# A change to a kernel

A Trainium2 kernel in raw Bass. Each change is traced through the code before it is run; then its result is given, and at the end why.

## The inputs

From the reference program:

~~~python
kernel_name = 'mk_vit_tower_cls_d2_tok_img768_r4_66144b'
~~~

The reference program's inputs, by name, type and shape:

~~~text
x: float32 [32, 3, 64, 64]
cls_tok: float32 [1, 1, 192]
L0_tok_W: float32 [192, 768]
L0_tok_b: float32 [192]
L0_attn_w_qkv: float32 [192, 576]
L0_attn_b_qkv: float32 [576]
L0_attn_w_l: float32 [12, 12]
L0_attn_b_l: float32 [12]
L0_attn_w_w: float32 [12, 12]
L0_attn_b_w: float32 [12]
L0_attn_w_proj: float32 [192, 192]
L0_attn_b_proj: float32 [192]
L0_ffn_norm_scale: float32 [192]
L0_ffn_gate_w: float32 [16, 192]
L0_ffn_gate_b: float32 [16]
L0_ffn_mlp1_w: float32 [16, 768, 192]
L0_ffn_mlp1_b: float32 [16, 768]
L0_ffn_mlp2_w: float32 [16, 192, 384]
L0_ffn_mlp2_b: float32 [16, 192]
L1_attn_Wb: float32 [192, 192]
L1_attn_bb: float32 [192]
L1_attn_Wd: float32 [192, 1]
L1_attn_bd: float32 [1]
L1_attn_Wi: float32 [192, 192]
L1_attn_bi: float32 [192]
L1_attn_gamma: float32 [192]
L1_attn_beta: float32 [192]
L1_ffn_router_w: float32 [192, 8]
L1_ffn_wi: float32 [8, 192, 768]
L1_ffn_wo: float32 [8, 768, 192]
~~~

## The kernel

This version passes the check below. Parts that the changes do not touch are left out, as marked.

~~~python
import math
from contextlib import ExitStack
import concourse.bass as bass
from concourse import mybir
F32 = mybir.dt.float32
F32R = mybir.dt.float32r
BF16 = mybir.dt.bfloat16
I32 = mybir.dt.int32
ALU = mybir.AluOpType
ACT = mybir.ActivationFunctionType
AX_X = mybir.AxisListType.X
IMAGES, PATCHES, DIM = 32, 16, 192
SEQ = PATCHES + 1
TOKENS = IMAGES * SEQ
IMG_TILE = 7
TILE = IMG_TILE * SEQ
NTILES = -(-IMAGES // IMG_TILE)
# ... lines 18 to 23 stand in the diff
HEADS, HDIM = 12, 16
HG = HEADS // 2
HROWS = HG * SEQ
HD = HG * HDIM
E0, F0, TOPK = 16, 384, 4
# ... lines 29 to 32 left out
C0, C1 = F0 // 128, F1 // 128
W1C = 768
W2C0, W2C1 = C0 * DIM, C1 * DIM
NBLK = DIM // 3
LIMIT = 7.0
EPS = 1e-5
PI = 3.14159265358979
TWO_PI_HI = 6.28125
TWO_PI_LO = 2 * PI - TWO_PI_HI
MAGIC = 12582912.0
def layout(blocks):
    at, out = 0, {}
# ... lines 45 to 55 left out
RW, RW_COLS = layout([
    ("ones", 128), ("bv", DIM), ("bw", HEADS * SEQ), ("b2", DIM)])
def build(nc, xp, tokw, rows, pk1, pk2, w0, w1, out):
    ctx = ExitStack()
    with ctx:
        def sb(name, shape, dt=F32, stack=ctx):
            return stack.enter_context(nc.sbuf_tensor(name, shape, dt))
# ... lines 63 to 69 stand in the diff
        xw = sb("xw", [128, NTILES, DIM])
        xt = sb("xt", [128, 2, TOKENS])
        stats = sb("stats", [128, NTILES, 6])
        mv = sb("mv", [128, NTILES, 2])
# ... lines 74 to 79 stand in the diff
        gmax = sb("gmax", [128, NTILES])
        gsum = sb("gsum", [128, NTILES])
        grec = sb("grec", [128, NTILES])
        gexp = sb("gexp", [128, NTILES, E0])
# ... lines 84 to 86 left out
        same = [sb(f"same{k}", [128, NTILES, E0]) for k in range(2)]
# ... lines 88 to 92 left out
        eps_col, half_pi_col = eps_t[:, 0:1], hpi_t[:, 0:1]
        comb_t = sb("comb_t", [16, TOKENS])
# ... lines 95 to 113 left out
        raw1 = [sb(f"raw1_{k}", [128, 2 * W1C]) for k in range(2)]
        raw2 = [sb(f"raw2_{k}", [128, W2C1]) for k in range(2)]
        w1_hi = [sb(f"w1_hi{k}", [128, 2 * W1C], F32R) for k in range(2)]
        w1_lo = [sb(f"w1_lo{k}", [128, 2 * W1C], F32R) for k in range(2)]
# ... lines 118 to 135 left out
        abd = [sb(f"abd{k}", [128, HEADS, TILE], stack=early) for k in range(3)]
        qd = sb("qd", [128, 2, IMAGES, HROWS], stack=early)
        early.close()
# ... lines 139 to 162 stand in the diff
        hid_lo = [sb(f"hid_lo{k}", [128, C0, TOKENS], F32R, stack=late) for k in range(2)]
        w2_hi = [sb(f"w2_hi{k}", [128, 2 * W2C1], F32R, stack=late) for k in range(2)]
        lin = sb("lin", [128, C0, TOKENS], stack=late)
        gact = sb("gact", [128, C0, TOKENS], stack=late)
        comb_bc = sb("comb_bc", [128, E0, TOKENS], stack=late)
        late.close()
        last = ExitStack()
# ... lines 170 to 172 left out
        xsrt = sb("xsrt", [128, 3, TOKENS + HALF], F32R, stack=last)
# ... lines 174 to 177 left out
        acc = gact
        rows_dram = nc.dram_tensor("rows_dram", (TOKENS, ROW), F32).ap()
        comb_dram = nc.dram_tensor("comb_dram", (E0, TOKENS), F32).ap()
        ps = ctx.enter_context(nc.psum_tensor("ps", [128, 8, 512], F32))
# ... lines 182 to 184 left out
        def p2(name, r=128):
            a, n = PK2[name]
            return pk2_sb[0:r, a:a + n]
# ... lines 188 to 191 left out
        def rw(name, r=1):
            a, n = RW[name]
            return rows_sb[0:r, a:a + n]
        def tile_cols(i):
            return slice(TILE * i, TILE * i + ROWS[i])
        tokw_in, rows_in, pk1_in, pk2_in, ident_in = (sem(n) for n in ("tokw_in", "rows_in", "pk1_in", "pk2_in", "ident_in"))
        xp_in = [sem(f"xp_in{i}") for i in range(NTILES)]
        cleared = sem("cleared")
        tok_mm, dve_step = sem("tok_mm"), sem("dve_step")
        ln = [dict(mean=sem(f"ln{k}_mean"), sd=sem(f"ln{k}_sd"), xn=sem(f"ln{k}_xn")) for k in range(5)]
        tr = [dict(mm=sem(f"tr{k}_mm"), act=sem(f"tr{k}_act"), dve=sem(f"tr{k}_dve")) for k in range(5)]
        qk_mm, q_ready, k_ready, v_mm, v_ready = (sem(n) for n in ("qk_mm", "q_ready", "k_ready", "v_mm", "v_ready"))
        qd_ready, sc_mm, sco_ready, mixes_ready, lg_mm, lg_ready = (sem(n) for n in (
            "qd_ready", "sc_mm", "sco_ready", "mixes_ready", "lg_mm", "lg_ready"))
        lg_shift, exp_ready, prob_ready = (sem(n) for n in ("lg_shift", "exp_ready", "prob_ready"))
        mix_mm, abd_ready, abd_act, proj_mm = (
            sem(n) for n in ("mix_mm", "abd_ready", "abd_act", "proj_mm"))
        rms_sd, rms_rs, scaled_ready, t_ready = (sem(n) for n in ("rms_sd", "rms_rs", "scaled_ready", "t_ready"))
        wq_split, p2_split, v_out, qkv_in, bv_in = (sem(n) for n in ("wq_split", "p2_split", "v_out", "qkv_in", "bv_in"))
        rt = [dict(mm=sem(f"rt{k}_mm"), shift=sem(f"rt{k}_shift"), exp=sem(f"rt{k}_exp")) for k in range(2)]
# ... lines 212 to 218 stand in the diff
               for k, names in enumerate((
                   ("w1_hi", "w1_lo", "w2_hi", "w2_lo", "up", "gact", "lin", "scaled", "clamp", "aval", "hid_hi", "hid_lo", "down"),
                   ("w1_hi", "w1_lo", "w2_hi", "w2_lo", "up", "hid_hi", "hid_lo", "down", "y_act", "y_dve")))]
        wall_mm, bvec_ready, dec_ready, inj_ready = (sem(n) for n in ("wall_mm", "bvec_ready", "dec_ready", "inj_ready"))
# ... lines 223 to 235 stand in the diff
        UP_BANKS = (0, 1, 2, 6)
        Y_BANKS = ((4, 5), (3, 7))
        FINAL_BANKS = (0, 1, 2, 6, 3)
# ... lines 239 to 245 stand in the diff
        ATTEND_BANKS = (0, 1, 2, 3, 4)
        PROJ_BANKS = (5, 6, 7, 0, 1)
        TURN_BANKS = {0: (0, 1, 2, 3, 4), 2: (2, 3, 4, 5, 6), 3: (1, 2, 3, 4, 5), 4: (5, 6, 7, 0, 1)}
        QKV_AT = slice(PK1["wqkv_a"][0], PK1["wqkv_b"][0] + 3 * DIM)
        QKV_TAIL = slice(PK1["wqkv_b"][0], QKV_AT.stop)
# ... lines 251 to 267 left out
        def _(sp):
            sp.dma_start(tokw_sb[:], tokw.rearrange("p (c d) -> p c d", d=DIM)).then_inc(tokw_in, 16)
            for i in range(NTILES):
                cols = slice(PIXC * TILE * i, PIXC * (TILE * i + ROWS[i]))
                sp.dma_start(xp_sb[:, cols], xp[:, cols]).then_inc(xp_in[i], 16)
            sp.dma_start(pk1_sb[:, QKV_AT.start:QKV_TAIL.start], pk1[:, QKV_AT.start:QKV_TAIL.start]).then_inc(qkv_in, 16)
            for half in (slice(0, KB), slice(KB, 128)):
# ... lines 275 to 281 stand in the diff
            for half in (slice(0, KB), slice(KB, 128)):
                sp.dma_start(pk2_sb[half, SPLIT2_TAIL], pk2[0:KB, SPLIT2_TAIL]).then_inc(pk2_in, 16)
            def load1(layer, dram, e, k):
                sp.dma_start(raw1[k][:], dram[bass.ds(e, 1), :, 0:2 * W1C].rearrange("a p c -> (a p) c"))\
                  .then_inc(layer["s"]["raw1"][k], 16)
# ... lines 287 to 323 left out
        def _(act):
            act.dma_start(ident[:], pk1[:, 0:128]).then_inc(ident_in, 16)
            def root(k, i):
                r = ROWS[i]
                act.wait_ge(ln[k]["mean"], i + 1)
                if k == 0 and i == 0:
                    act.wait_ge(cleared, CLEARED)
                act.activation(sd[0:r, i:i + 1], mv[0:r, i, 1:2], ACT.Sqrt, bias=eps_t[0:r, :]).then_inc(ln[k]["sd"], 1)
            def high_turned(k, i):
                act.wait_ge(tr[k]["mm"], i + 1)
                act.activation(xs[:, :, tile_cols(i)], ps[:, TURN_BANKS[k][i], 0:256].rearrange("p (c t) -> p c t", c=2)
                               [:, :, 0:ROWS[i]], ACT.Copy).then_inc(tr[k]["act"], 1)
# ... lines 336 to 441 left out
            def period0(p, k, pair, age, has_up, has_next):
# ... lines 443 to 484 left out
                if has_up:
# ... lines 486 to 489 left out
                    if age == 0:
                        gated(2)
                        split_w2_whole()
                        high(0, p, age > 0)
                    else:
                        high(0, p, age > 0)
                        gated(2)
# ... lines 497 to 504 stand in the diff
                    high_turned(3, i - 2)
            high_turned(3, 3)
            high_turned(3, 4)
            def wall_out(func, dst, n, half):
                bank, a = 2 * (n // 2) + half, 64 * (n % 2)
                act.wait_ge(wall_mm, bank // 2 + 1)
                return act.activation(dst, ps[a:a + 64, bank, 0:HALF], func, bias=p2("ball")[a:a + 64, n:n + 1])
# ... lines 512 to 553 stand in the diff
                act.activation(xcat[0:r, i, 0:DIM], xn[0:r, i, :], ACT.Copy).then_inc(cat_hi, 1)
            exps(1, E1)
            act.wait_ge(count_mm, 1)
            act.activation(counts[:], ps[0:E1 * NTILES, COUNT_BANK, 0:128], ACT.Copy).then_inc(count_out, 1)
            def sorted_out(half, c):
                act.wait_ge(sort_mm, half + 1)
# ... lines 560 to 583 left out
            def y_out(b):
                s = moe[1]
                to = 0 if b == 0 else act.value_load(offs[0:1, b:b + 1], min_val=0, max_val=TOKENS)
# ... lines 587 to 610 left out
        def _(pool):
            pool.memset(eps_t[:], EPS).then_inc(cleared, 1)
            pool.memset(eps2_t[:], EPS * EPS).then_inc(cleared, 1)
            pool.memset(hpi_t[:], PI / 2).then_inc(cleared, 1)
# ... lines 615 to 620 stand in the diff
            pool.iota(at_row[:], [[1, TOKENS]], base=0, channel_multiplier=0, allow_small_or_imprecise_dtypes=True)\
                .then_inc(pool_step, 1)
# ... lines 623 to 655 left out
            pool.dma_start(comb_dram[:, :], comb_t[:]).then_inc(comb_out, 16)
            pool.wait_ge(comb_out, 16)
            for n, (a, b) in enumerate(((1, 2), (2, 4), (4, E0))):
                pool.dma_start(comb_bc[:, a:b, :], comb_dram[a:b, :].rearrange("e t -> (e t)").partition_broadcast(128)
                               .rearrange("p (e t) -> p e t", t=TOKENS)).then_inc(comb_in[n], 16)
# ... lines 661 to 674 stand in the diff
                                        h[0:r, i, :], None).then_inc(rows_out, 16)
            pool.wait_ge(rows_out, 16 * NTILES)
            n = len(SORTED) - 1
            pool.dma_start(hsrt[:, 0:n, :], rows_dram[0:128 * n, :].rearrange("(c p) d -> p c d", p=128)).then_inc(hs_in, 16)
            pool.dma_start(hsrt[0:SORTED[n], n, :], rows_dram[128 * n:TOKENS, :]).then_inc(hs_in, 16)
# ... lines 680 to 685 left out
        def _(dve):
            own = [0]
            def mark(ins):
                own[0] += 1
                ins.then_inc(dve_step, 1)
            def then(ins):
                mark(ins)
                dve.wait_ge(dve_step, own[0])
            def row_stats(k, src, i):
                s, r = ln[k], ROWS[i]
                then(dve.bn_stats(stats[0:r, i, :], src[0:r, i, 0:DIM]))
                dve.bn_aggr(mv[0:r, i, :], stats[0:r, i, :]).then_inc(s["mean"], 1)
# ... lines 698 to 704 left out
            def low_turned(k, i):
                r, bank, cols = ROWS[i], TURN_BANKS[k][i], tile_cols(i)
                dve.wait_ge(tr[k]["act"], i + 1)
                dve.tensor_tensor(xa_lo[:, cols], ps[:, bank, 0:r], xs[:, 0, cols].bitcast(F32), ALU.subtract)\
                   .then_inc(tr[k]["dve"], 1)
                dve.tensor_tensor(xs[64:128, 1, cols], ps[64:128, bank, 128:128 + r], xs[64:128, 1, cols].bitcast(F32),
                                  ALU.subtract).then_inc(tr[k]["dve"], 1)
            def layer_norm(k, t, src, opened):
                for i in range(NTILES):
                    opened(i)
                    row_stats(k, src, i)
                    if i >= 1:
                        normalized(k, src, i - 1)
                    if i >= 3:
                        low_turned(t, i - 3)
                normalized(k, src, NTILES - 1)
                for i in range(2, NTILES):
                    low_turned(t, i)
# ... lines 723 to 842 left out
                dve.scalar_tensor_tensor(xw[0:r, i, :], h[0:r, i, 0:DIM], mv[0:r, i, 0:1], p2("scale", r), ALU.subtract, ALU.mult)\
# ... lines 844 to 881 left out
            def period0(p, k, pair, age, has_up, has_next):
# ... lines 883 to 906 left out
                def low_w1_half(n):
                    a, to = n * W1C, moe[0 if has_next else 1]
                    dve.wait_ge(s["up"], 6 * p)
                    dve.wait_ge(to["w1_hi"], (2 * p + 2 if has_next else 2 * (1 - k)) + n + 1)
                    dve.tensor_tensor(w1_lo[1 - k][:, a:a + W1C], raw1[1 - k][:, a:a + W1C],
                                      w1_hi[1 - k][:, a:a + W1C].bitcast(F32), ALU.subtract).then_inc(to["w1_lo"], 1)
# ... lines 913 to 948 left out
                if has_up:
                    scaled(0, p)
                    low_w1_half(0)
# ... lines 952 to 960 stand in the diff
                    clamp(1, p)
                    value(1, p)
                    low(0, p, True)
            logits()
# ... lines 965 to 1059 stand in the diff
                    dve.tensor_tensor(xcat[0:r, i, to], xn[0:r, i, of], xcat[0:r, i, of].bitcast(F32), ALU.subtract)\
                       .then_inc(cat_lo, 1)
            each = [128, NTILES, E1]
            g, x, v = gl[:, :, 0:E1], gexp[:, :, 0:E1], same[0][:, :, 0:E1]
            dve.wait_ge(rt[1]["mm"], NTILES)
            bank = ps[:, 6, 0:NTILES * E1].rearrange("p (t e) -> p t e", e=E1)
# ... lines 1066 to 1134 left out
            def low_w1_half(b, n):
                s, k, a = moe[1], b % 2, n * W1C
                dve.wait_ge(s["up"], C1 * b - C1)
                dve.wait_ge(s["w1_hi"], 2 * b + n + 1)
                dve.tensor_tensor(w1_lo[k][:, a:a + W1C], raw1[k][:, a:a + W1C], w1_hi[k][:, a:a + W1C].bitcast(F32),
                                  ALU.subtract).then_inc(s["w1_lo"], 1)
# ... lines 1141 to 1169 left out
        def _(pe):
# ... lines 1171 to 1176 left out
            def norm_turned(k, t, i):
                pe.wait_ge(ln[k]["xn"], i + 1)
                turned(t, xn, i)
# ... lines 1180 to 1312 left out
            def up0(p, k, j, age):
                s = moe[0]
                if age or j > 1:
                    pe.wait_ge(s["lin" if j % 2 else "gact"], C0 * p + j // 2)
# ... lines 1317 to 1335 stand in the diff
                  .then_inc(s["down"], 1)
            def combine_rows():
                pe.wait_ge(comb_ready, 1)
                for i, r in enumerate(ROWS):
                    b, c = (0, 128 * i) if i < 4 else (1, 0)
                    pe.transpose(ps[0:E0, b, c:c + r], comb[0:r, i, :], ident[0:r, 0:r]).then_inc(ct_mm, 1)
            def broadcast_first():
                pe.wait_ge(ct_ready, 2)
                for hh in range(2):
# ... lines 1345 to 1350 stand in the diff
                    pe.wait_ge(s["w1_hi"], 2 * p + 2)
                    pe.wait_ge(s["w1_lo"], 2 * p + 2)
                for j in range(6):
                    if has_up:
# ... lines 1355 to 1398 stand in the diff
            slots = E1 * NTILES
            flat = hot[0:TILE].rearrange("p e t -> p (e t)")
            pe.wait_ge(hot_ready, 1)
            pe.matmul(ps[0:slots, COUNT_BANK, 0:128], flat, all_ones[0:TILE, :], start=True, stop=True, skip_group_check=True)\
# ... lines 1403 to 1405 left out
            pe.matmul(ps[0:128, PLACE_BANK, 0:slots], counts[:], later[0:slots, 0:slots], start=False, stop=True,
                      skip_group_check=True).then_inc(place_mm, 1)
            def sort(half):
                for i, r in enumerate(ROWS):
# ... lines 1410 to 1412 left out
                    for c in range(3):
                        ins = pe.matmul(ps[:, SORT_BANKS[half][c], 0:HALF], xcat[0:r, i, 128 * c:128 * c + 128],
                                        pick[0:r, i, half * HALF:(half + 1) * HALF], start=(i == 0), stop=(i == NTILES - 1),
                                        skip_group_check=True)
# ... lines 1417 to 1419 left out
            def up1(b, j, at):
                s, n, k = moe[1], C1 * b + j, b % 2
                x = [xsrt[:, c, at] for c in range(3)]
                hi, lo = w1_hi[k], w1_lo[k]
# ... lines 1424 to 1428 left out
            def down1(b, c):
# ... lines 1430 to 1432 left out
                main, tail, low = w[:, 0:128], w[:, 128:256], w[:, 256:384]
                hi, lo = (t[k][:].rearrange("p c t -> p (c t)")[:, c * HALF:(c + 1) * HALF] for t in (hid_hi, hid_lo))
# ... lines 1435 to 1474 left out
def lay_out(a):
# ... lines 1476 to 1482 left out
    def pack(where, cols, parts, n=128):
        out = np.zeros((n, cols), np.float32)
        for name, (at, width) in where.items():
# ... lines 1486 to 1499 left out
    rows = pack(RW, RW_COLS, {
        "ones": np.ones((1, 128), np.float32), "bv": bqkv[None, 2 * DIM:],
        "bw": np.repeat(a["L0_attn_b_w"], SEQ)[None], "b2": a["L0_ffn_mlp2_b"]}, 16)
# ... lines 1503 to 1505 left out
    at = np.arange(HROWS)
# ... lines 1507 to 1517 left out
    ball = np.concatenate([comps(a["L1_attn_bb"]), np.repeat(a["L1_attn_bd"], NBLK)[None], comps(a["L1_attn_bi"])], axis=1)
    ball = ball.reshape(7, NBLK).T
# ... lines 1520 to 1529 left out
    def expert_blocks(first, second):
        E, C = first.shape[0], second.shape[1] // 128
        tail = first[:, KA:DIM]
# ... lines 1533 to 1552 left out
~~~

## The check

Each version is built for the chip and then run in the instruction-level simulator with its race detector on. The run must end, and the outputs must be finite and agree with the reference within bounds. A version can fail by a data race, a semaphore race, a deadlock, NaN or inf, wrong values, a read of memory that it has not written, or a refusal by the build. The simulator fills memory that was never written with NaN and refuses most reads of bytes that still belong to an earlier tile.

## Change 1, to the kernel above

~~~diff
--- before.py
+++ after.py
@@ -18,6 +18,8 @@
 TILE_IMGS = [min(IMG_TILE, IMAGES - IMG_TILE * i) for i in range(NTILES)]
 ROWS = [n * SEQ for n in TILE_IMGS]
 HALF = TOKENS // 2
+PAD_A = IMAGES // 2 - 2 * IMG_TILE
+PAD_B = IMG_TILE - PAD_A
 KA, KB = 128, DIM - 128
 PIX = 768
 PIXC = PIX // 128
@@ -63,7 +65,7 @@
         def sem(name):
             return ctx.enter_context(nc.semaphore(name))
         pk2_sb = sb("pk2_sb", [128, PK2_COLS])
-        rows_sb = sb("rows_sb", [16, RW_COLS])
+        rows_sb = sb("rows_sb", [16, RW_COLS + KB])
         ident = sb("ident", [128, 128])
         h = sb("h", [128, NTILES, ROW])
         xn = sb("xn", [128, NTILES, DIM])
@@ -74,6 +76,7 @@
         sd = sb("sd", [128, NTILES])
         rstd = sb("rstd", [128, NTILES])
         rstd3 = sb("rstd3", [128, NTILES])
+        xn_off = sb("xn_off", [128, NTILES])
         rms = sb("rms", [128, NTILES])
         rrms = sb("rrms", [128, NTILES])
         gl = sb("gl", [128, NTILES, E0])
@@ -139,24 +142,25 @@
         scan = ExitStack()
         bvec = sb("bvec", [128, 3, HALF], stack=scan)
         bsq = sb("bsq", [128, 3, HALF], stack=scan)
-        bun = sb("bun", [128, 3, HALF], stack=scan)
-        qv = sb("qv", [128, 3, HALF], stack=scan)
-        dq = sb("dq", [128, 3, HALF], stack=scan)
-        wq = sb("wq", [128, 3, HALF], stack=scan)
-        qq = sb("qq", [128, 3, HALF], stack=scan)
-        qx = sb("qx", [128, 3, HALF], stack=scan)
+        cross = sb("cross", [128, 3, HALF], stack=scan)
+        fsq = sb("fsq", [128, 3, HALF], stack=scan)
+        fcross = sb("fcross", [128, 3, HALF], stack=scan)
+        gvec = sb("gvec", [128, 3, HALF], stack=scan)
         dec = sb("dec", [128, HALF], stack=scan)
-        norm = sb("norm", [128, HALF], stack=scan)
-        rnorm = sb("rnorm", [128, HALF], stack=scan)
+        nsq = sb("nsq", [128, HALF], stack=scan)
+        h_norm = sb("h_norm", [128, HALF], stack=scan)
+        rhalf = sb("rhalf", [128, HALF], stack=scan)
         half_ang = sb("half_ang", [128, HALF], stack=scan)
         turns = sb("turns", [128, HALF], stack=scan)
         habs = sb("habs", [128, HALF], stack=scan)
         sin_h = sb("sin_h", [128, HALF], stack=scan)
         cos_h = sb("cos_h", [128, HALF], stack=scan)
+        sinc = sb("sinc", [128, HALF], stack=scan)
+        f_sq = sb("f_sq", [128, HALF], stack=scan)
+        g_of = sb("g_of", [128, HALF], stack=scan)
+        cos_a = sb("cos_a", [128, HALF], stack=scan)
         rmat = sb("rmat", [128, SEQ, 3, 4, IMAGES // 2], stack=scan)
-        hs = sb("hs", [128, SEQ, 4, IMAGES // 2], stack=scan)
-        prod = sb("prod", [128, 3, 4, IMAGES // 2], stack=scan)
-        hz = sb("hz", [128, 3, TOKENS], stack=scan)
+        hs = sb("hs", [128, PAD_A + IMAGES // 2 + PAD_B, SEQ, 3], stack=scan)
         scan.close()
         late = ExitStack()
         hid_hi = [sb(f"hid_hi{k}", [128, C0, TOKENS], F32R, stack=late) for k in range(2)]
@@ -212,7 +216,7 @@
         comb_ready = sem("comb_ready")
         b1_ready, hx_ready, hb_ready = (sem(n) for n in ("b1_ready", "hx_ready", "hb_ready"))
         ct_mm, ct_ready, acc_ready, ot_mm = (sem(n) for n in ("ct_mm", "ct_ready", "acc_ready", "ot_mm"))
-        comb_out, bc_mm = sem("comb_out"), sem("bc_mm")
+        comb_out, bc_mm, acc_tail = sem("comb_out"), sem("bc_mm"), sem("acc_tail")
         comb_in = [sem(f"comb_in{k}") for k in range(3)]
         moe = [dict(raw1=[sem(f"m{k}_raw1_{j}") for j in range(2)], raw2=[sem(f"m{k}_raw2_{j}") for j in range(2)],
                     **{n: sem(f"m{k}_{n}") for n in names})
@@ -223,13 +227,13 @@
         nsq_ready, norm_ready, ang_ready, sin_ready = (
             sem(n) for n in ("nsq_ready", "norm_ready", "ang_ready", "sin_ready"))
         scan_step = [sem(f"scan_step{k}") for k in range(2)]
-        base2_ready, hz_act, hz_dve, ht_mm, ht_ready = (
-            sem(n) for n in ("base2_ready", "hz_act", "hz_dve", "ht_mm", "ht_ready"))
+        base2_ready, ht_mm, ht_first = sem("base2_ready"), sem("ht_mm"), sem("ht_first")
         cat_hi, cat_lo, hot_ready, count_mm, count_out, place_mm, pick_ready, sort_mm, xs_act, xs_dve = (
             sem(n) for n in ("cat_hi", "cat_lo", "hot_ready", "count_mm", "count_out", "place_mm", "pick_ready", "sort_mm",
                              "xs_act", "xs_dve"))
         offs_ready, row_ready, rows_out, hs_in, o_ready, pool_step = (
             sem(n) for n in ("offs_ready", "row_ready", "rows_out", "hs_in", "o_ready", "pool_step"))
+        shift4, habs_ready = sem("shift4"), sem("habs_ready")
         stored = sem("stored")
         SORT_BANKS = ((0, 1, 2), (3, 4, 5))
         COUNT_BANK, PLACE_BANK = 3, 7
@@ -239,7 +243,7 @@
         ACC_BANKS = (0, 1, 2, 3)
         OUT_BANKS = (4, 5, 6, 7, 0)
         QUARTERS = (0, 2, 1, 3)
-        CLEARED = 12
+        CLEARED = 13
         SCORE_BANKS = (5, 6, 7, 0)
         MIXED_BANKS = (1, 2, 3, 4)
         HEADS_BANKS = (5, 6, 7, 3, 4)
@@ -275,7 +279,7 @@
                 sp.dma_start(pk1_sb[half, QKV_TAIL], pk1[0:KB, QKV_TAIL]).then_inc(qkv_in, 16)
             sp.dma_start(pk1_sb[:, QKV_AT.stop:PK1_COLS], pk1[:, QKV_AT.stop:PK1_COLS]).then_inc(pk1_in, 16)
             sp.dma_start(bv_rows[:], rows[0:1, RW["bv"][0]:RW["bv"][0] + DIM].partition_broadcast(128)).then_inc(bv_in, 16)
-            sp.dma_start(rows_sb[:], rows).then_inc(rows_in, 16)
+            sp.dma_start(rows_sb[:, 0:RW_COLS], rows).then_inc(rows_in, 16)
             sp.dma_start(wmix[HROWS:HROWS + 1, 0].rearrange("p g n -> p (g n)"),
                          rows[0:1, RW["bw"][0]:RW["bw"][0] + HEADS * SEQ]).then_inc(rows_in, 16)
             sp.dma_start(pk2_sb[:, 0:SPLIT2_TAIL.start], pk2[:, 0:SPLIT2_TAIL.start]).then_inc(pk2_in, 16)
@@ -497,8 +501,9 @@
                         split_w2_whole()
             exps(0, E0)
             periods(act, E0, period0, 1)
-            act.wait_ge(moe[0]["down"], 6 * E0)
-            act.activation(acc[:, 0, :].rearrange("p (a b) -> p a b", a=2), ps[:, 0:2, 0:HALF], ACT.Copy).then_inc(acc_ready, 1)
+            for hh in range(2):
+                act.wait_ge(moe[0]["down"], 6 * E0 - 1 + hh)
+                act.activation(acc[:, 0, hh * HALF:(hh + 1) * HALF], ps[:, ACC_BANKS[hh], 0:HALF], ACT.Copy).then_inc(acc_ready, 1)
             for i in range(NTILES):
                 root(2, i)
                 if i >= 2:
@@ -512,42 +517,51 @@
             for c in range(3):
                 wall_out(ACT.Identity, bvec[0:64, c, :], c, 0).then_inc(bvec_ready, 1)
             act.wait_ge(nsq_ready, 1)
-            act.activation(norm[:], norm[:], ACT.Sqrt).then_inc(norm_ready, 1)
-            for half in range(2):
-                wall_out(ACT.Sigmoid, dec[64 * half:64 * half + 64, :], 3, half).then_inc(dec_ready, 1)
-            act.wait_ge(ang_ready, 2)
+            act.activation(h_norm[:], nsq[:], ACT.Sqrt, scale=0.25).then_inc(norm_ready, 1)
+            act.wait_ge(ang_ready, 1)
             act.activation(sin_h[:], half_ang[:], ACT.Sin).then_inc(sin_ready, 1)
+            act.activation(habs[:], half_ang[:], ACT.Abs).then_inc(habs_ready, 1)
+            act.wait_ge(habs_ready, 1)
             act.activation(cos_h[:], habs[:], ACT.Sin, scale=-1.0, bias=half_pi_col).then_inc(sin_ready, 1)
+            for hh in range(2):
+                wall_out(ACT.Sigmoid, dec[64 * hh:64 * hh + 64, :], 3, hh).then_inc(dec_ready, 1)
             halves = "p (b t) -> p b t"
-            for half in range(2):
+            for hh in range(2):
                 for c in range(2):
-                    bank, a, o = 4 + half, 64 * c, 64 * half
+                    bank, a, o = 4 + hh, 64 * c, 64 * hh
                     act.wait_ge(wall_mm, bank // 2 + 1)
                     act.activation(rmat[o:o + 64, :, c, 3, :].rearrange("p t b -> p b t"),
                                    ps[a:a + 64, bank, 0:HALF].rearrange(halves, t=SEQ), ACT.Identity,
                                    bias=p2("ball")[a:a + 64, 4 + c:5 + c]).then_inc(inj_ready, 1)
             act.wait_ge(wall_mm, 4)
-            for half in range(2):
-                act.activation(rmat[64 * half:64 * half + 64, :, 2, 3, :].rearrange("p t b -> p b t"),
-                               ps[0:64, 6 + half, 0:HALF].rearrange(halves, t=SEQ), ACT.Identity,
+            for hh in range(2):
+                act.activation(rmat[64 * hh:64 * hh + 64, :, 2, 3, :].rearrange("p t b -> p b t"),
+                               ps[0:64, 6 + hh, 0:HALF].rearrange(halves, t=SEQ), ACT.Identity,
                                bias=p2("ball")[0:64, 6:7]).then_inc(inj_ready, 1)
-            for chain in range(2):
-                act.wait_ge(scan_step[chain], 2 * SEQ - 2)
-            act.wait_ge(hx_ready, NTILES + 1)
-            for c in range(3):
-                act.activation(hz[0:64, c, 0:HALF].rearrange(halves, t=SEQ),
-                               hs[0:64, :, c, :].rearrange("p t b -> p b t"), ACT.Copy).then_inc(hz_act, 1)
-            for i, r in enumerate(ROWS):
-                act.wait_ge(ht_mm, i + 1)
-                act.activation(xw[0:r, i, :].rearrange("p (b c) -> p c b", c=3),
-                               ps[0:r, i, 0:DIM].rearrange("p (c b) -> p c b", c=3), ACT.Copy).then_inc(ht_ready, 1)
-            act.wait_ge(ln[3]["mean"], NTILES)
-            act.activation(sd[:], mv[:, :, 1], ACT.Sqrt, bias=eps_col).then_inc(ln[3]["sd"], 1)
-            for i in range(NTILES):
-                root(4, i)
-                if i >= 2:
-                    high_turned(4, i - 2)
+            def scaled_shifted(i):
+                r = ROWS[i]
+                act.wait_ge(shift4, i + 1)
+                act.activation(xn[0:r, i, :], h[0:r, i, 0:DIM], ACT.Identity, scale=rstd[0:r, i:i + 1], bias=xn_off[0:r, i:i + 1])\
+                   .then_inc(ln[4]["xn"], 1)
+            root(3, 0)
+            root(4, 0)
+            root(3, 1)
+            scaled_shifted(0)
+            root(4, 1)
+            root(3, 2)
+            high_turned(4, 0)
+            scaled_shifted(1)
+            root(4, 2)
+            root(3, 3)
+            high_turned(4, 1)
+            scaled_shifted(2)
+            root(4, 3)
+            root(3, 4)
+            high_turned(4, 2)
+            scaled_shifted(3)
+            root(4, 4)
             high_turned(4, 3)
+            scaled_shifted(4)
             high_turned(4, 4)
             for i, r in enumerate(ROWS):
                 act.wait_ge(ln[4]["xn"], i + 1)
@@ -615,6 +629,7 @@
             pool.memset(h[:], 0.0).then_inc(pool_step, 1)
             pool.wait_ge(pool_step, 1)
             pool.iota(h[:, :, DIM + 1].bitcast(I32), [[TILE, NTILES]], base=0, channel_multiplier=1).then_inc(cleared, 1)
+            pool.memset(rows_sb[:, RW_COLS:], 0.0).then_inc(cleared, 1)
             pool.memset(mv[:], 1.0).then_inc(cleared, 1)
             pool.memset(gl[:], 0.0).then_inc(cleared, 1)
             pool.memset(v_pad[:], 0.0).then_inc(cleared, 1)
@@ -661,14 +676,14 @@
             pool.wait_ge(ln[1]["xn"], NTILES)
             for i, r in enumerate(ROWS):
                 pool.tensor_tensor(h[0:r, i, 0:DIM], h[0:r, i, 0:DIM], xn[0:r, i, :], ALU.add).then_inc(hx_ready, 1)
-            pool.wait_ge(tr[3]["mm"], NTILES)
-            pool.memset(hz[:], 0.0).then_inc(hx_ready, 1)
-            pool.memset(xsrt[:, :, TOKENS:].bitcast(F32), 0.0).then_inc(cleared, 1)
             pool.wait_ge(ln[2]["xn"], NTILES)
             for i, r in enumerate(ROWS):
                 pool.tensor_tensor(h[0:r, i, 0:DIM], h[0:r, i, 0:DIM], xn[0:r, i, :], ALU.add).then_inc(hx_ready, 1)
-                pool.wait_ge(hx_ready, NTILES + 2 + i)
+                pool.wait_ge(hx_ready, NTILES + 1 + i)
                 pool.tensor_tensor(h[0:r, i, 0:DIM], h[0:r, i, 0:DIM], p2("beta", r), ALU.add).then_inc(base2_ready, 1)
+            for chain in range(2):
+                pool.wait_ge(scan_step[chain], 2 * SEQ - 2)
+            pool.memset(xsrt[:, :, TOKENS:].bitcast(F32), 0.0).then_inc(cleared, 1)
             pool.wait_ge(row_ready, 2)
             for i, r in enumerate(ROWS):
                 pool.indirect_dma_start(rows_dram[:, :], bass.IndirectOffsetOnAxis(ap=place_i[0:r, i:i + 1], axis=0),
@@ -952,9 +967,6 @@
                     clamp(0, p)
                     value(0, p)
                 low(2, p - 1, age > 1)
-                if not has_up:
-                    low_w1_half(0)
-                    low_w1_half(1)
                 if has_up:
                     scaled(1, p)
                     low_w1_half(1)
@@ -965,95 +977,137 @@
             largest()
             dve.wait_ge(b1_ready, 2)
             periods(dve, E0, period0, 1)
-            dve.wait_ge(moe[0]["down"], 6 * E0)
-            dve.tensor_copy(acc[:, 1, :].rearrange("p (a b) -> p a b", a=2), ps[:, 2:4, 0:HALF]).then_inc(acc_ready, 1)
+            for hh in range(2):
+                dve.wait_ge(moe[0]["down"], 6 * E0 - 1 + hh)
+                dve.tensor_copy(acc[:, 1, hh * HALF:(hh + 1) * HALF], ps[:, ACC_BANKS[2 + hh], 0:HALF]).then_inc(acc_tail, 1)
             def combined(i):
                 r = ROWS[i]
                 dve.wait_ge(ot_mm, i + 1)
                 dve.wait_ge(hx_ready, i + 1)
                 then(dve.tensor_tensor(h[0:r, i, 0:DIM], ps[0:r, OUT_BANKS[i], 0:DIM], h[0:r, i, 0:DIM], ALU.add))
             layer_norm(2, 3, h, combined)
-            mark(dve.memset(hs[:, :, 3, :], 1.0))
-            for c in range(3):
+            for n in range(2):
+                s, a = moe[1], n * W1C
+                dve.wait_ge(s["w1_hi"], 2 + n + 1)
+                dve.tensor_tensor(w1_lo[1][:, a:a + W1C], raw1[1][:, a:a + W1C], w1_hi[1][:, a:a + W1C].bitcast(F32),
+                                  ALU.subtract).then_inc(s["w1_lo"], 1)
+            mark(dve.memset(hs[:, 0:PAD_A], 0.0))
+            mark(dve.memset(hs[:, PAD_A + IMAGES // 2:], 0.0))
+            def bvec_out(c):
                 bank, a = 2 * (c // 2) + 1, 64 * (c % 2)
                 dve.wait_ge(wall_mm, bank // 2 + 1)
-                dve.tensor_scalar(bvec[64:128, c, :], ps[a:a + 64, bank, 0:HALF], p2("ball")[a:a + 64, c:c + 1], None,
-                                  ALU.add).then_inc(bvec_ready, 1)
-            dve.wait_ge(bvec_ready, 6)
-            then(dve.tensor_tensor(bsq[:], bvec[:], bvec[:], ALU.mult))
-            then(dve.tensor_tensor(norm[:], bsq[:, 0, :], bsq[:, 1, :], ALU.add))
-            dve.tensor_tensor(norm[:], norm[:], bsq[:, 2, :], ALU.add).then_inc(nsq_ready, 1)
+                mark(dve.tensor_scalar(bvec[64:128, c, :], ps[a:a + 64, bank, 0:HALF], p2("ball")[a:a + 64, c:c + 1], None, ALU.add))
+            def square(c):
+                dve.wait_ge(bvec_ready, c + 1)
+                mark(dve.tensor_tensor(bsq[:, 2 - c, :], bvec[:, c, :], bvec[:, c, :], ALU.mult))
+            bvec_out(0)
+            bvec_out(1)
+            dve.wait_ge(dve_step, own[0])
+            square(0)
+            square(1)
+            dve.wait_ge(dve_step, own[0])
+            mark(dve.tensor_tensor(nsq[:], bsq[:, 2, :], bsq[:, 1, :], ALU.add))
+            bvec_out(2)
+            dve.wait_ge(dve_step, own[0])
+            square(2)
+            dve.wait_ge(dve_step, own[0])
+            dve.scalar_tensor_tensor(nsq[:], nsq[:], 1e-16, bsq[:, 0, :], ALU.max, ALU.add).then_inc(nsq_ready, 1)
+            mark(dve.scalar_tensor_tensor(cross[:, 2, :], bvec[:, 0, :], -1.0, bvec[:, 1, :], ALU.mult, ALU.mult))
             dve.wait_ge(norm_ready, 1)
-            then(dve.tensor_scalar(norm[:], norm[:], 1e-8, None, ALU.max))
-            mark(dve.tensor_scalar(turns[:], norm[:], 0.25 / PI, MAGIC, ALU.mult, ALU.add))
-            then(dve.tensor_scalar(half_ang[:], norm[:], 0.5, None, ALU.mult))
+            then(dve.tensor_scalar(turns[:], h_norm[:], 0.5 / PI, MAGIC, ALU.mult, ALU.add))
             then(dve.tensor_scalar(turns[:], turns[:], MAGIC, None, ALU.subtract))
-            then(dve.scalar_tensor_tensor(half_ang[:], turns[:], -TWO_PI_HI, half_ang[:], ALU.mult, ALU.add))
+            then(dve.scalar_tensor_tensor(half_ang[:], turns[:], -TWO_PI_HI, h_norm[:], ALU.mult, ALU.add))
             then(dve.scalar_tensor_tensor(half_ang[:], turns[:], -TWO_PI_LO, half_ang[:], ALU.mult, ALU.add))
             dve.tensor_scalar(half_ang[:], half_ang[:], 3.1415925, -3.1415925, ALU.min, ALU.max).then_inc(ang_ready, 1)
-            dve.wait_ge(ang_ready, 1)
-            dve.scalar_tensor_tensor(habs[:], half_ang[:], -1.0, half_ang[:], ALU.mult, ALU.max).then_inc(ang_ready, 1)
-            then(dve.reciprocal(rnorm[:], norm[:]))
-            mark(dve.tensor_tensor(bun[:, 0, :], bvec[:, 2, :], rnorm[:], ALU.mult))
-            mark(dve.scalar_tensor_tensor(bun[:, 1, :], bvec[:, 1, :], -1.0, rnorm[:], ALU.mult, ALU.mult))
-            then(dve.tensor_tensor(bun[:, 2, :], bvec[:, 0, :], rnorm[:], ALU.mult))
+            then(dve.reciprocal(rhalf[:], h_norm[:]))
+            dve.wait_ge(sin_ready, 1)
+            mark(dve.scalar_tensor_tensor(cos_a[:], sin_h[:], -2.0, sin_h[:], ALU.mult, ALU.mult))
+            then(dve.tensor_tensor(sinc[:], sin_h[:], rhalf[:], ALU.mult))
+            mark(dve.tensor_tensor(f_sq[:], sinc[:], sinc[:], ALU.mult))
+            dve.wait_ge(sin_ready, 2)
+            mark(dve.tensor_tensor(g_of[:], sinc[:], cos_h[:], ALU.mult))
+            mark(dve.scalar_tensor_tensor(cross[:, 0, :], bvec[:, 1, :], -1.0, bvec[:, 2, :], ALU.mult, ALU.mult))
+            mark(dve.tensor_tensor(cross[:, 1, :], bvec[:, 0, :], bvec[:, 2, :], ALU.mult))
+            dve.wait_ge(dec_ready, 2)
+            dve.wait_ge(dve_step, own[0])
+            mark(dve.scalar_tensor_tensor(f_sq[:], f_sq[:], 0.5, dec[:], ALU.mult, ALU.mult))
+            mark(dve.tensor_tensor(g_of[:], g_of[:], dec[:], ALU.mult))
+            then(dve.scalar_tensor_tensor(cos_a[:], cos_a[:], 1.0, dec[:], ALU.add, ALU.mult))
             by = [128, 3, HALF]
-            dve.wait_ge(dec_ready, 2)
-            d2 = dec[:].unsqueeze(1).to_broadcast(by)
-            dve.wait_ge(sin_ready, 1)
-            then(dve.tensor_tensor(qv[:], bun[:], sin_h[:].unsqueeze(1).to_broadcast(by), ALU.mult))
-            then(dve.scalar_tensor_tensor(dq[:], qv[:], 2.0, d2, ALU.mult, ALU.mult))
-            mark(dve.tensor_tensor(qq[:], dq[:], qv[:], ALU.mult))
-            mark(dve.tensor_tensor(qx[:, 0:2, :], dq[:, 0:2, :], qv[:, 1:3, :], ALU.mult))
-            mark(dve.tensor_tensor(qx[:, 2, :], dq[:, 0, :], qv[:, 2, :], ALU.mult))
-            dve.wait_ge(sin_ready, 2)
-            mark(dve.tensor_tensor(wq[:], dq[:], cos_h[:].unsqueeze(1).to_broadcast(by), ALU.mult))
-            dve.wait_ge(dve_step, own[0] - 3)
-            then(dve.tensor_tensor(bsq[:], d2, qq[:], ALU.subtract))
-            def entry(o, c):
-                return rmat[:, :, o, c, :].rearrange("p t b -> p b t")
+            mark(dve.tensor_tensor(fcross[:], cross[:], f_sq[:].unsqueeze(1).to_broadcast(by), ALU.mult))
+            mark(dve.tensor_tensor(gvec[:], bvec[:], g_of[:].unsqueeze(1).to_broadcast(by), ALU.mult))
+            then(dve.tensor_tensor(fsq[:], bsq[:], f_sq[:].unsqueeze(1).to_broadcast(by), ALU.mult))
+            entries = rmat[:].rearrange("p t o c b -> p (o c) b t")
             def by_image(ap):
-                return ap.rearrange("p (b t) -> p b t", t=SEQ)
-            for o, (a, b) in enumerate(((1, 2), (2, 0), (0, 1))):
-                mark(dve.tensor_tensor(entry(o, o), by_image(bsq[:, a, :]), by_image(qq[:, b, :]), ALU.subtract))
-            for o, c, pair, w, op in ((0, 1, 0, 2, ALU.subtract), (0, 2, 2, 1, ALU.add), (1, 0, 0, 2, ALU.add),
-                                      (1, 2, 1, 0, ALU.subtract), (2, 0, 2, 1, ALU.subtract), (2, 1, 1, 0, ALU.add)):
-                mark(dve.tensor_tensor(entry(o, c), by_image(qx[:, pair, :]), by_image(wq[:, w, :]), op))
+                return ap.rearrange("p k (b t) -> p k b t", t=SEQ)
+            mark(dve.tensor_tensor(entries[:, 0:11:5], by_image(fsq[:]), cos_a[:].rearrange("p (b t) -> p b t", t=SEQ).unsqueeze(1)
+                                   .to_broadcast([128, 3, IMAGES // 2, SEQ]), ALU.add))
+            for at, parts, op in ((slice(1, 3), slice(0, 2), ALU.subtract), (slice(6, 7), slice(2, 3), ALU.subtract),
+                                  (slice(4, 9, 4), slice(0, 2), ALU.add), (slice(9, 10), slice(2, 3), ALU.add)):
+                mark(dve.tensor_tensor(entries[:, at], by_image(fcross[:, parts, :]), by_image(gvec[:, parts, :]), op))
+            QI = IMAGES // 4
+            def state(t, chain):
+                a = PAD_A + chain * QI
+                return hs[:, a:a + QI, t, :].rearrange("p b c -> p c b")
             dve.wait_ge(inj_ready, 6)
-            then(dve.tensor_copy(hs[:, 0, 0:3, :], rmat[:, 0, :, 3, :]))
-            QI = IMAGES // 4
+            for chain in range(2):
+                mark(dve.tensor_copy(state(0, chain), rmat[:, 0, :, 3, chain * QI:(chain + 1) * QI]))
+            dve.wait_ge(dve_step, own[0])
             for t in range(1, SEQ):
                 for chain in range(2):
                     im = slice(chain * QI, (chain + 1) * QI)
                     if t > 1:
                         dve.wait_ge(scan_step[chain], 2 * t - 2)
-                    dve.tensor_tensor(prod[:, :, :, im], rmat[:, t, :, :, im], hs[:, t - 1, :, im].unsqueeze(1)
-                                      .to_broadcast([128, 3, 4, QI]), ALU.mult).then_inc(scan_step[chain], 1)
+                    turn = rmat[:, t, :, 0:3, im]
+                    dve.tensor_tensor(turn, turn, state(t - 1, chain).unsqueeze(1).to_broadcast([128, 3, 3, QI]), ALU.mult)\
+                       .then_inc(scan_step[chain], 1)
                 for chain in range(2):
                     im = slice(chain * QI, (chain + 1) * QI)
                     dve.wait_ge(scan_step[chain], 2 * t - 1)
-                    dve.tensor_reduce(hs[:, t, 0:3, im], prod[:, :, :, im].rearrange("p o c b -> p o b c"), AX_X, ALU.add)\
+                    dve.tensor_reduce(state(t, chain), rmat[:, t, :, :, im].rearrange("p o c b -> p o b c"), AX_X, ALU.add)\
                        .then_inc(scan_step[chain], 1)
-            for chain in range(2):
-                dve.wait_ge(scan_step[chain], 2 * SEQ - 2)
-            dve.wait_ge(hx_ready, NTILES + 1)
-            for c in range(3):
-                dve.tensor_copy(by_image(hz[64:128, c, HALF:TOKENS]), hs[64:128, :, c, :].rearrange("p t b -> p b t"))\
-                   .then_inc(hz_dve, 1)
-            for i, r in enumerate(ROWS):
-                dve.wait_ge(ht_ready, i + 1)
-                row_stats(3, xw, i)
+            def states_normed(i):
+                r = ROWS[i]
+                dve.wait_ge(ht_mm, i + 1)
+                row_stats(3, ps, i)
                 dve.wait_ge(ln[3]["mean"], i + 1)
-                dve.scalar_tensor_tensor(xw[0:r, i, :], xw[0:r, i, :], mv[0:r, i, 0:1], p2("gamma", r), ALU.subtract,
+                dve.scalar_tensor_tensor(xw[0:r, i, :], ps[0:r, i, 0:DIM], mv[0:r, i, 0:1], p2("gamma", r), ALU.subtract,
                                          ALU.mult).then_inc(t_ready, 1)
-            dve.wait_ge(ln[3]["sd"], 1)
-            then(dve.reciprocal(rstd3[:], sd[:]))
             def summed(i):
                 r = ROWS[i]
+                dve.wait_ge(ln[3]["sd"], i + 1)
+                then(dve.reciprocal(rstd3[0:r, i:i + 1], sd[0:r, i:i + 1]))
                 dve.wait_ge(base2_ready, i + 1)
                 dve.wait_ge(t_ready, NTILES + i + 1)
                 then(dve.scalar_tensor_tensor(h[0:r, i, 0:DIM], xw[0:r, i, :], rstd3[0:r, i:i + 1], h[0:r, i, 0:DIM], ALU.mult, ALU.add))
-            layer_norm(4, 4, h, summed)
+                row_stats(4, h, i)
+            def shifted(i):
+                r = ROWS[i]
+                dve.wait_ge(ln[4]["sd"], i + 1)
+                then(dve.reciprocal(rstd[0:r, i:i + 1], sd[0:r, i:i + 1]))
+                dve.wait_ge(ln[4]["mean"], i + 1)
+                dve.scalar_tensor_tensor(xn_off[0:r, i:i + 1], mv[0:r, i, 0:1], -1.0, rstd[0:r, i:i + 1], ALU.mult, ALU.mult)\
+                   .then_inc(shift4, 1)
+            states_normed(0)
+            summed(0)
+            states_normed(1)
+            shifted(0)
+            summed(1)
+            states_normed(2)
+            shifted(1)
+            summed(2)
+            low_turned(4, 0)
+            states_normed(3)
+            shifted(2)
+            summed(3)
+            low_turned(4, 1)
+            states_normed(4)
+            shifted(3)
+            summed(4)
+            low_turned(4, 2)
+            shifted(4)
+            low_turned(4, 3)
+            low_turned(4, 4)
             for i, r in enumerate(ROWS):
                 dve.wait_ge(cat_hi, i + 1)
                 for to, of in ((slice(DIM, DIM + KB), slice(KA, DIM)), (slice(DIM + KB, 2 * DIM), slice(0, KA))):
@@ -1317,19 +1371,19 @@
                 col = (j // 2 + C0 * (j % 2)) * 128
                 by_halves([ps[:, 4 + 2 * (j % 2) + hh, 0:HALF] for hh in range(2)], w1_products(w1_hi[k], w1_lo[k], col))\
                     .then_inc(s["up"], 1)
-            def down0(e, k, j, first, last):
+            def down0(e, k, j, last):
                 s, c, hh = moe[0], j // 2, j % 2
                 cols = slice(hh * HALF, (hh + 1) * HALF)
                 w = w2_hi[k][:, c * 2 * DIM:(c + 1) * 2 * DIM]
                 main, tail, low = w[:, 0:128], w[:, 128:256], w[:, 256:384]
-                begin, end = first and c == 0, last and c == C0 - 1
+                end = last and c == C0 - 1
                 hi, lo = hid_hi[0][:, c, cols], hid_lo[0][:, c, cols]
                 pe.wait_ge(s["w2_hi"], e + 1)
                 pe.wait_ge(s["hid_hi"], C0 * e + c + 1)
-                pe.matmul(ps[:, ACC_BANKS[hh], 0:HALF], main, hi, start=begin, stop=False, skip_group_check=True)
+                pe.matmul(ps[:, ACC_BANKS[hh], 0:HALF], main, hi, start=False, stop=False, skip_group_check=True)
                 pe.wait_ge(s["w2_lo"], 2 * e + 2)
                 pe.matmul(ps[:, ACC_BANKS[hh], 0:HALF], low, hi, start=False, stop=False, skip_group_check=True)
-                pe.matmul(ps[:, ACC_BANKS[2 + hh], 0:HALF], tail, hi, start=begin, stop=False, skip_group_check=True)
+                pe.matmul(ps[:, ACC_BANKS[2 + hh], 0:HALF], tail, hi, start=False, stop=False, skip_group_check=True)
                 pe.wait_ge(s["hid_lo"], C0 * e + c + 1)
                 pe.matmul(ps[:, ACC_BANKS[hh], 0:HALF], main, lo, start=False, stop=end, skip_group_check=True)
                 pe.matmul(ps[:, ACC_BANKS[2 + hh], 0:HALF], tail, lo, start=False, stop=end, skip_group_check=True)\
@@ -1345,6 +1399,11 @@
                     ins = pe.matmul(ps[:, 2 + hh, 0:HALF], rw("ones"), comb_t[0:1, hh * HALF:(hh + 1) * HALF], start=True,
                                     stop=True, skip_group_check=True)
                 ins.then_inc(bc_mm, 1)
+            def bias_sums(n):
+                a = RW["b2"][0] + 128 * n
+                for hh in range(2):
+                    pe.matmul(ps[:, ACC_BANKS[2 * n + hh], 0:HALF], rows_sb[0:E0, a:a + 128], comb_t[:, hh * HALF:(hh + 1) * HALF],
+                              start=True, stop=False, skip_group_check=True)
             def period0(p, k, pair, age, has_up, has_next):
                 s = moe[0]
                 if has_up:
@@ -1355,44 +1414,66 @@
                         up0(p, k, j, age)
                     if age == 1 and j == 0:
                         pe.wait_ge(s["scaled"], C0)
+                        bias_sums(1)
                     if age:
-                        down0(p - 1, 1 - k, j, age == 1, not has_up)
+                        down0(p - 1, 1 - k, j, not has_up)
                     if age == 0 and j == 3:
                         combine_rows()
                     if age == 0 and j == 4:
                         broadcast_first()
+                        bias_sums(0)
             periods(pe, E0, period0, 1)
-            pe.wait_ge(acc_ready, 2)
-            for i, r in enumerate(ROWS):
-                at = ps[0:r, OUT_BANKS[i], :]
-                pe.matmul(at[:, 0:DIM], comb_t[:, tile_cols(i)], rw("b2", E0), start=True, stop=False, skip_group_check=True)
-                pe.matmul(at[:, 0:KA], acc[:, 0, tile_cols(i)], ident[:], start=False, stop=False, skip_group_check=True)
-                pe.matmul(at[:, KA:DIM], acc[:, 1, tile_cols(i)], p2("sel"), start=False, stop=True, skip_group_check=True)\
+            def summed_turned(i):
+                at = ps[0:ROWS[i], OUT_BANKS[i], :]
+                pe.wait_ge(acc_ready, 1 if i < 2 else 2)
+                pe.wait_ge(acc_tail, 1 if i < 2 else 2)
+                pe.transpose(at[:, 0:KA], acc[:, 0, tile_cols(i)], ident[:])
+                pe.matmul(at[:, KA:DIM], acc[:, 1, tile_cols(i)], p2("sel"), start=True, stop=True, skip_group_check=True)\
                   .then_inc(ot_mm, 1)
-            for i in range(NTILES):
-                norm_turned(2, 3, i)
+            summed_turned(0)
+            summed_turned(1)
+            summed_turned(2)
+            norm_turned(2, 3, 0)
+            summed_turned(3)
+            norm_turned(2, 3, 1)
+            summed_turned(4)
+            norm_turned(2, 3, 2)
+            norm_turned(2, 3, 3)
+            norm_turned(2, 3, 4)
             x_split(3)
             hi_a, hi_b, lo_a, lo_b = p2_parts("wall")
             for n in range(4):
                 w = slice(2 * n * NBLK, min(2 * n + 2, 7) * NBLK)
                 dsts = [ps[0:128, 2 * n + hh, 0:HALF] if n < 3 else ps[0:64, 6 + hh, 0:HALF] for hh in range(2)]
                 by_halves(dsts, products(hi_a[:, w], hi_b[:, w], lo_a[:, w], lo_b[:, w])).then_inc(wall_mm, 1)
-            pe.wait_ge(hz_act, 3)
-            pe.wait_ge(hz_dve, 3)
-            pe.wait_ge(hx_ready, NTILES + 1)
+            for chain in range(2):
+                pe.wait_ge(scan_step[chain], 2 * SEQ - 2)
             pe.wait_ge(inj_ready, 6)
-            for i, r in enumerate(ROWS):
-                a, b = tile_cols(i).start, tile_cols(i).stop
+            of_token = hs[:].rearrange("p i t c -> p (i t) c")
+            at0 = PAD_A * SEQ
+            def states_turned(i):
+                r, a, b = ROWS[i], tile_cols(i).start, tile_cols(i).stop
                 for c in range(3):
-                    at = ps[0:r, i, c * NBLK:(c + 1) * NBLK]
+                    to = ps[0:r, i, c:DIM:3]
                     if b <= HALF:
-                        ins = pe.transpose(at, hz[0:64, c, a:b], ident[0:64, 0:64])
+                        ins = pe.transpose(to, of_token[0:64, at0 + a:at0 + b, c], ident[0:64, 0:64])
                     elif a >= HALF:
-                        ins = pe.transpose(at, hz[64:128, c, a:b], ident[64:128, 64:128])
+                        ins = pe.transpose(to, of_token[64:128, at0 + a - HALF:at0 + b - HALF, c], ident[64:128, 64:128])
                     else:
-                        ins = pe.matmul(at, hz[:, c, a:b], p2("sel"), start=True, stop=True, skip_group_check=True)
+                        pe.matmul(to, of_token[0:64, at0 + a:at0 + b, c], ident[0:64, 0:64], start=True, stop=False,
+                                  skip_group_check=True).then_inc(ht_first, 1)
+                        pe.wait_ge(ht_first, c + 1)
+                        ins = pe.matmul(to, of_token[64:128, at0 + a - HALF:at0 + b - HALF, c], ident[64:128, 64:128], start=False,
+                                        stop=True, skip_group_check=True)
                 ins.then_inc(ht_mm, 1)
-            for i in range(NTILES):
+            states_turned(0)
+            states_turned(1)
+            states_turned(2)
+            norm_turned(4, 4, 0)
+            states_turned(3)
+            norm_turned(4, 4, 1)
+            states_turned(4)
+            for i in range(2, NTILES):
                 norm_turned(4, 4, i)
             x_split(4)
             route("rout", E1, 6, rt[1]["mm"])
~~~

### Trace

1. Hunks in order.
 - PAD_A = 16-14 = 2, PAD_B = 5.
 - `rows_sb` gains KB=64 columns; `xn_off` is new.
 - The scan stack is rebuilt; `hs` becomes [128, 23, 17, 3].
 - Semaphores: `acc_tail`, `ht_first`, `shift4`, `habs_ready` in; `hz_act`, `hz_dve`, `ht_ready` out. CLEARED goes 12 to 13.
 - The rows DMA is narrowed to RW_COLS.
 - ACT: `acc` evacuated by halves, square root scaled, Abs on ACT, layer norms 3 and 4 interleaved.
 - Pool: pad memset added, hz memset dropped, xsrt memset moved, `hx_ready` target lowered.
 - DVE: `low_w1_half` moved, rotation and scan rewritten, tail norms reordered.
 - PE: `bias_sums`, `down0` without `begin`, `summed_turned`, `states_turned`.

2. Pad and bias. RW offsets: ones 0, bv 128, bw 320, b2 524, RW_COLS 716. `bias_sums(1)` reads columns 652..780, and 716+64 = 780, so it stays in bounds. Columns 716..779 come from the Pool memset, which increments `cleared`; the ACT wait on CLEARED stands at the first root, upstream of all PE layer work. One memset and one count are added together, so 13 agrees. The later xsrt memset is a fourteenth increment, far after that wait.

3. Do the bias matmuls write a bank still in use? Banks 0,1 hold the `combine_rows` transposes; `bias_sums(0)` comes after `broadcast_first`, which waits `ct_ready` 2. Banks 2,3 hold the broadcast, and `pe.wait_ge(s["scaled"], C0)` stands before `bias_sums(1)`. All four banks get start=True before the first `down0` at age 1, so dropping `begin` leaves no bank unopened. The tail bank receives bias in rows 0..63 and zeros in 64..127, and `sel` then folds them.

4. Halved evacuation. `down` rises by 6 per expert; j=4 of expert 15 brings 95, closing hh=0 (banks 0,2), and j=5 brings 96 for banks 1,3. Waits 95 and 96 match. The Trainium skill states that matmuls complete in program order. Tiles 0 and 1 end at column 238 < 272, so value 1 of `acc_ready` and `acc_tail` suffices; tile 2 (238..357) takes 2. Turn bank 1 for `norm_turned(2,3,0)` follows a wait of 2.

5. Is there a cycle in layer norm 2? DVE normalizes tile 0 while at i=1 and tile 1 at i=2, needing only `ot_mm` 3. PE then passes `norm_turned(2,3,0)`, issues `summed_turned(3)`, `norm_turned(...,1)` and `summed_turned(4)`. DVE at i=3 and i=4 finds each. No cycle.

6. Moved w1_lo. The old block at p=16, k=0 wrote `w1_lo[1]` and waited `w1_hi` 2+n+1; the new one waits the same. Its lost wait on `up` 96 is covered by `down` 96 on the same engine. The SP waits are left out; DVE's intervening layer norm visibly needs only PE, ACT and Pool.

7. Overlay. Old scan: 59520 bytes. New: 6×3264 + 13×1088 + 13056 + 4692 = 51476, so it covers no byte the old scan did not. The pads of `hs` are memset after `layer_norm(2)`, after the last `acc` read. The xsrt memset now waits for both scan chains, but PE may still be reading `hs`; in the passing code the same memset ran unordered beside the scan's writes, so its bytes cannot lie inside the old scan range, which contains the new one.

8. Rotation algebra. h_norm = n/2 and sinc = sin(h)/h. Then f = 0.5·sinc²·dec is dec·(1-cos)/n², and g = sinc·cos_h·dec is dec·sin/n. The old axis was (b2,-b1,b0); its entry (0,0) leaves b2², and `bsq[:, 2 - c, :]` puts b2² at 0. Old (0,1) = -b1b2·f - b0·g; new index 1 is `fcross[0]-gvec[0]`, equal. Old (2,0) = b0b2·f + b1·g; new index 8 is equal. Index 6 and 9 match with cross[2] = -b0b1. Diagonal slice 0:11:5 gives 0,5,10; injection slots 3,7,11 are untouched. Each operand has three free dims.

9. `nsq`, `f_sq`, `g_of`: DVE reads each only after `dve.wait_ge(dve_step, own[0])` or a `then`. `bvec_ready` now counts only ACT, reaching 3, and `square(c)` waits c+1 besides its own marks.

10. Scan. t=1: rmat entries and both state copies are awaited. The product goes in place with identical patterns; the reduce sums four slots, slot 3 being the injection, replacing the old row of ones. t=9 waits 16 then 17; t=16 waits 30 then 31, ending at 32 = 2·SEQ-2.

11. `states_turned`. Tile 2 low half: 34+238 = 272 to 391 = 23·17, images 14,15 then five pad images. High half: 0 to 119, two pad images then images 16..20. All bytes are written. Output columns c::3 match the old (b c) order.

12. Row tiles. The two matmuls of tile 2 use partitions 0:64 and 64:128 into bank 2. `pe.wait_ge(ht_first, c + 1)` orders the first before the second, which accumulates. Is the second of c=0 ordered with the first of c=1? No wait stands between them; columns are disjoint but the bank is shared. The skill says different row tiles may not access one bank at once, software being responsible. The bytes never overlap, and in program order start=True comes only after the last matmul of a group. This remains a possible bank conflict.

13. Tail chain. `sd` column i: root(4,i) waits ln4 mean, issued after the `rstd3` reciprocal was awaited. `mv` is restated only after `t_ready`. `xn` is written by ACT after `shift4`, itself after `base2_ready`. Pool target: 5 + (i+1) = NTILES+1+i, right without the memset.

14. Order of the tail: DVE `low_turned(4,0)` needs ACT `high_turned(4,0)`, which follows root(3,2), satisfied by `states_normed(2)`; PE `norm_turned(4,4,0)` needs `scaled_shifted(0)`, which stands earlier. `shifted(2)` needs root(4,2), after `scaled_shifted(1)`, and shift4 is 2 by then. `shifted(4)` needs root(4,4), after `scaled_shifted(3)`, with shift4 at 4. No cycle. Turn bank 0 at i=3 follows DVE's reads of tile 0.

15. Forecast: values, counts and ordering close. The riskiest access is the unguarded row-tile alternation in bank 2; its accumulating pairs are closed by `ht_first`, and the rest touch disjoint columns. A pass is the likelier result, with a bank conflict as the main alternative.

Verdict before the run: it passes the check (chance of passing: 66 in 100).

### Result

The version failed with a data race.

~~~text
PsumBankConflict: PSUM bank conflict (core 0): PE WRITE(ps) and the earlier PE WRITE(ps) both use PSUM bank 2, partitions 0-31, and nothing orders them: the earlier instruction is PE instruction #1826 and engine PE is only synchronized with PE instructions through #1825. PSUM collision: two Tensor Engine matmuls from different row tiles (stationary operands at SBUF partitions 64 and 0, tiling mode 64x128) write the same PSUM bank quadrant (partitions 0-118 and 0-118) without ordering. The PE array runs different row tiles of one tiling mode concurrently; on trn2 this is NRT error 1004 (PSUM_COLLISION) at 4 or more fp32 columns per matmul and silently wrong sums at 1-2 columns.
Prior Instruction I-3954 :  PE Matmult wait:S[ht_first]>=1 out=[dt.float32@ps_set+1024:[[4096, 119], [3, 64]]] in=[dt.float32@ident_set+8256:[[128, 64], [1, 64]], dt.float32@hs_set+75072:[[1173, 64], [3, 119]]] start_tensor_calc=False stop_tensor_calc=True tile_size=(64, 128) tile_position=(64, 0) 
Current Instruction I-3955 :  PE Matmult out=[dt.float32@ps_set+1025:[[4096, 119], [3, 64]]] in=[dt.float32@ident_set:[[128, 64], [1, 64]], dt.float32@hs_set+817:[[1173, 64], [3, 119]]] start_tensor_calc=True stop_tensor_calc=False tile_size=(64, 128) tile_position=(0, 0)  update:S[ht_first]++1
~~~

## Trying a fix

Step 12 found it: I-3954 is the upper-half matmul for c=0 (ps_set+1024), I-3955 the lower-half one for c=1 (ps_set+1025), and no wait parts them. A repair that keeps this alternation must order both tile switches; batching the halves with start=True retained would clear unfinished columns' bits.

~~~diff
--- before.py
+++ after.py
@@ -1461,9 +1461,13 @@
                         ins = pe.transpose(to, of_token[64:128, at0 + a - HALF:at0 + b - HALF, c], ident[64:128, 64:128])
                     else:
+                        if c:
+                            pe.wait_ge(ht_first, 2 * c)
                         pe.matmul(to, of_token[0:64, at0 + a:at0 + b, c], ident[0:64, 0:64], start=True, stop=False,
                                   skip_group_check=True).then_inc(ht_first, 1)
-                        pe.wait_ge(ht_first, c + 1)
+                        pe.wait_ge(ht_first, 2 * c + 1)
                         ins = pe.matmul(to, of_token[64:128, at0 + a - HALF:at0 + b - HALF, c], ident[64:128, 64:128], start=False,
                                         stop=True, skip_group_check=True)
+                        if c < 2:
+                            ins.then_inc(ht_first, 1)
                 ins.then_inc(ht_mm, 1)
             states_turned(0)
~~~

The six matmuls of tile 2 now alternate with waits 1, 2, 3, 4 and 5 on ht_first, each met by the preceding matmul. The last one increments only ht_mm, so no count is missing and no wait can block. Each start=True follows a finished column group. The other tiles stay on one row tile per bank. What remains is a later fault in the reordered tail or the moved xsrt memset, which the stop may have hidden. Chance of passing: 83 in 100.

The patched version passed the check.

The run confirms that ordering every change of row tile in tile 2 removes the conflict and that nothing else in the change fails the check; the patched version was not run on a chip. The patch cures the fault. Its alternating order has five tile switches, and each needs its wait. Tiles 0, 1, 3 and 4 need no mend, since each keeps to one row tile.

## Why change 1 failed

The deciding rule stands in the PSUM page of the Trainium skill: different row tiles may not write one bank at the same time, and software must order them. Disjoint columns do not help. On a chip the harm is real: the page measures error 1004 at four or more columns per matmul, and these write 64. Before the change, one 128-row `p2("sel")` matmul per `c` served this tile, so it had no second row tile.

The trace in hindsight. Step 12 saw the missing wait but left it as "a possible bank conflict". The weighing in step 15 was wrong: "the rest touch disjoint columns" was taken as mitigation. Its first sentence, "values, counts and ordering close", was false for the ordering, because step 12 had already found a pair with no wait between them.

The printed code settled it. In the failing version the one wait between row tiles is `pe.wait_ge(ht_first, c + 1)`, which looks back to the low matmul of the same `c`. The high matmuls of c=0 and c=1 increment nothing, so no wait could order the low matmul that directly follows each. The edge is missing on every schedule, which makes the fault certain, not possible.

Step 7 placed the xsrt memset outside the scan range by arguing from the passing code, not from addresses. No fault is known there, and the patched version passes with that memset unchanged.

To carry over. When TensorE instructions from different row tiles of one tiling mode write the same quadrant of one PSUM bank, check for a wait or an explicit drain at each change of row tile; in a loop, that includes the change from the last matmul of one trip to the first of the next; disjoint columns do not excuse a missing one.
